# Loading of the x tiles in a raw Bass field-pair projection kernel: DRAM layout, split by rows over three issuing queues, and the semaphores that count the parts

A Trainium2 kernel in raw Bass, reviewed for correctness before it was run.

## The reference

~~~python
import numpy as np
import jax
import jax.numpy as jnp
def _softmax(x, axis=-1):
    return jax.nn.softmax(x, axis=axis)
def _gelu(x):
    return jax.nn.gelu(x, approximate=True)
def _silu(x):
    return jax.nn.silu(x)
def _sigmoid(x):
    return jax.nn.sigmoid(x)
def _layernorm(x, axis=-1, eps=1e-05):
    m = jnp.mean(x, axis=axis, keepdims=True)
    v = jnp.var(x, axis=axis, keepdims=True)
    return (x - m) / jnp.sqrt(v + eps)
def _scatter_add(tgt, idx, src, axis=0):
    return tgt.at[idx].add(src)
def _segment_sum(src, seg, n):
    return jax.ops.segment_sum(src, seg, n)
kernel_name = 'mk_rec_standalone_d1_rec_r8_19b5a3'
def setup_inputs(seed: int=0):
    np.random.seed(seed)
    _w = jnp.asarray
    def _rec_inputs():
        import jax
        import jax.numpy as jnp
        _rk = jax.random.key(seed)
        r_x = 7.22013e-05 + 1.00017 * jax.random.normal(jax.random.fold_in(_rk, 1), (2048, 32, 64), jnp.float32)
        return r_x
    r_x = _rec_inputs()
    def _L0_rec_setup():
        import jax, jax.numpy as jnp
        import numpy as np
        from itertools import combinations
        NUM_FIELDS = 32
        INPUT_DIM = 64
        BATCH = 512
        PAIRS = np.array(list(combinations(range(NUM_FIELDS), 2)), dtype=np.int32)
        key = jax.random.key(seed)
        k1, k2 = jax.random.split(key)
        x = jax.random.normal(k1, (BATCH, NUM_FIELDS, INPUT_DIM), dtype=jnp.float32)
        W = jax.random.normal(k2, (PAIRS.shape[0], INPUT_DIM, INPUT_DIM), dtype=jnp.float32) * 0.05
        return {'x': x, 'W': W}
    _L0_rec_all = _L0_rec_setup()
    _L0_rec_in = {k: v for k, v in _L0_rec_all.items() if k in ('W',)}
    del _L0_rec_all
    return {'r_x': r_x, 'L0_rec_W': _L0_rec_in['W']}
def reference(r_x, L0_rec_W):
    import jax
    import jax.numpy as jnp
    def _L0_rec_ref(x, W):
        import jax, jax.numpy as jnp
        import numpy as np
        from itertools import combinations
        NUM_FIELDS = 32
        INPUT_DIM = 64
        BATCH = 512
        PAIRS = np.array(list(combinations(range(NUM_FIELDS), 2)), dtype=np.int32)
        pi = jnp.asarray(PAIRS[:, 0])
        pj = jnp.asarray(PAIRS[:, 1])
        xi = x[:, pi, :]
        xj = x[:, pj, :]
        proj = jnp.einsum('bpd,pod->bpo', xi, W)
        return proj * xj
    y = _L0_rec_ref(r_x, L0_rec_W)
    return y
_drawn_inputs = setup_inputs
def setup_inputs(seed=0):
    import zlib
    import numpy as np
    out = dict(_drawn_inputs(seed))
    spreads = {}
    factors = {}
    for name, (base, spread) in spreads.items():
        noise = np.random.default_rng([zlib.crc32(name.encode()), seed]).standard_normal(out[name].shape)
        drawn = base * np.exp(spread * noise) if base else spread * noise
        out[name] = jnp.asarray(drawn.astype(out[name].dtype))
    for name, factor in factors.items():
        out[name] = (out[name] * factor).astype(out[name].dtype)
    return out
~~~

## The kernel before

This version passed the check below.

~~~python
from contextlib import ExitStack
import concourse.bass as bass
from concourse import mybir
F32 = mybir.dt.float32
ALU = mybir.AluOpType
ACT = mybir.ActivationFunctionType
P = 128
BANK = 512
UNIT = 2 * BANK
TURN_BEFORE = 10
LOAD_BEFORE = 3
WARM_UP = 16
MERGED = [[0, 1], [2, 3], [4, 5, 6], [7, 8, 9, 10]]
DMA_SCRATCH = 1024
def pair_index(i, j, fields):
    return i * (2 * fields - i - 1) // 2 + (j - i - 1)
def plan(fields, dim):
    fit = UNIT // dim
    steps, groups = [], []
    for i in range(0, fields // 2, 2):
        cut = fit if fields - 1 - i > fit + fit // 2 else fit // 2
        groups.append([len(steps), len(steps) + 1])
        steps.append(([(i, i + 1, cut)], [(i + 1, i + 2, cut)]))
        steps.append(([(i, i + 1 + cut, fields - 1 - i - cut)], [(i + 1, i + 2 + cut, fields - 2 - i - cut)]))
    def whole(*of):
        return [(i, i + 1, fields - 1 - i) for i in of]
    groups += [[len(steps), len(steps) + 1], [len(steps) + 2, len(steps) + 3], [len(steps) + 4]]
    steps += [(whole(16), whole(17)), (whole(18), whole(19)), (whole(20), whole(21)), (whole(22), whole(23)),
              (whole(24, 30, 26, 28), whole(25, 29, 27))]
    return steps, groups
def w_columns(fields, dim):
    at, ends = {}, [0, 0]
    for i in range(fields - 1):
        at[i] = ends[i % 2]
        ends[i % 2] += (fields - 1 - i) * dim
    return at, ends
def place(segments, dim):
    at, places = 0, []
    for _, _, n in segments:
        if at % BANK + n * dim > BANK and n * dim <= BANK:
            at = -(-at // BANK) * BANK
        places.append(at)
        at += n * dim
    assert at <= UNIT
    return places
class Tile:
    def __init__(self, number, parity, half, last=False):
        self.number, self.parity, self.half, self.last = number, parity, half, last
        self.first = isinstance(number, int) and number == 0
def field_pair_project(nc, x, w, ident, out, fields, dim):
    batch = x.shape[0]
    tiles = batch // P
    steps, groups = plan(fields, dim)
    w_at, w_ends = w_columns(fields, dim)
    assert 2 * dim == P and fields == 32 and tiles % 2 == 0 and tiles >= 4
    assert all(2 * c == fields * dim for c in (UNIT,))
    whole_tile = list(range(TURN_BEFORE)) + ["turn"] + list(range(TURN_BEFORE, len(steps)))
    last_tile = list(range(len(steps)))
    per_tile = len(whole_tile) // 2
    assert len(whole_tile) % 2 == 0
    def items(tile):
        for n, item in enumerate(last_tile if tile.last else whole_tile):
            yield item, (1 + n) % 2, tile.number * per_tile + (1 + n) // 2
    pool_steps = [s for s in range(len(steps) - 1) if s % 3 != 2]
    group_of = {s: g for g, group in enumerate(groups) for s in group}
    def group_range(g):
        segments = [seg for s in groups[g] for unit in steps[s] for seg in unit]
        first = min(pair_index(i, j, fields) for i, j, _ in segments)
        assert sum(n for _, _, n in segments) == max(
            pair_index(i, j, fields) + n for i, j, n in segments) - first
        return first, sum(n for _, _, n in segments)
    slot_of = [next(k for k, merged in enumerate(MERGED) if g in merged) for g in range(len(groups))]
    slots = len(MERGED)
    slot_range = [(group_range(m[0])[0], sum(group_range(g)[1] for g in m)) for m in MERGED]
    ends = {s: max(w_at[i] + (j - i - 1 + n) * dim for i, j, n in steps[s][0]) for s in range(len(steps))}
    w_cuts = [0, BANK] + [ends[s] for s in range(0, 4)] + [ends[s] for s in (5, 7, 9, 11, 13, 15)] + [
        w_ends[1], w_ends[0]]
    assert w_cuts == sorted(set(w_cuts))
    def w_needed(segments):
        to = max(w_at[i] + (j - i - 1 + n) * dim for i, j, n in segments)
        return next(c for c in range(len(w_cuts) - 1) if w_cuts[c + 1] >= to)
    def every_tile(emit):
        for t in range(tiles):
            emit(Tile(t, t % 2, t // 2, last=t == tiles - 1))
    def each_tile(eng, emit):
        emit(Tile(0, 0, 0))
        with eng.Fori(0, (tiles - 2) // 2) as t:
            emit(Tile(2 * t + 1, 1, t))
            emit(Tile(2 * t + 2, 0, t + 1))
        emit(Tile(tiles - 1, 1, tiles // 2 - 1, last=True))
    with ExitStack() as ctx:
        def sb(name, shape, dt=F32):
            return ctx.enter_context(nc.sbuf_tensor(name, shape, dt))
        def sem(name):
            return ctx.enter_context(nc.semaphore(name))
        w_sb = sb("w_sb", [P, w_ends[0]])
        x_sb = [sb(f"x_sb{h}", [P, fields * dim]) for h in range(2)]
        x_t = [sb(f"x_t{h}", [P, fields // 2, P]) for h in range(2)]
        ident_sb = sb("ident_sb", [P, P])
        staged = [sb(f"staged{k}", [P, n * dim]) for k, (_, n) in enumerate(slot_range)]
        proj = [[ctx.enter_context(nc.psum_tensor(f"proj{b}{h}", [P, UNIT], F32)) for h in range(2)]
                for b in range(2)]
        ident_loaded = sem("ident_loaded")
        x_first_loaded = [sem(f"x_first_loaded{h}") for h in range(2)]
        x_loaded = [sem(f"x_loaded{h}") for h in range(2)]
        w_loaded = [sem(f"w_loaded{c}") for c in range(len(w_cuts) - 1)]
        filled = [[sem(f"filled{b}{h}") for h in range(2)] for b in range(2)]
        emptied = [[sem(f"emptied{b}{h}") for h in range(2)] for b in range(2)]
        pool_scaled = [sem(f"pool_scaled{g}") for g in range(len(groups))]
        stored = [sem(f"stored{k}") for k in range(slots)]
        block = ctx.enter_context(nc.Block())
        def slot_free(eng, tile, k):
            if not tile.first:
                eng.wait_ge(stored[k], 16 * (tile.number + len(MERGED[k]) - 1))
        def staged_part(s, i, j, n):
            k = slot_of[group_of[s]]
            to = (pair_index(i, j, fields) - slot_range[k][0]) * dim
            return staged[k][:, to:to + n * dim]
        @block.sync
        def _(sp):
            def emit(tile):
                where = {item: (b, use) for item, b, use in items(tile)}
                fine = tile.first or tile.last
                for these in [[g] for g in range(len(groups))] if fine else MERGED:
                    k, g = slot_of[these[0]], these[-1]
                    first, n = group_range(these[0])[0], sum(group_range(h)[1] for h in these)
                    pooled = [h for h in these if any(s in pool_steps for s in groups[h])]
                    if pooled and these[0] == 0:
                        sp.wait_ge(pool_scaled[pooled[-1]], tile.number + 1)
                    b, use = where[groups[g][-1]]
                    sp.wait_ge(emptied[b][groups[g][-1] not in pool_steps], use + 1)
                    if pooled and these[0] > 0:
                        sp.wait_ge(pool_scaled[pooled[-1]], tile.number + 1)
                    at = (first - slot_range[k][0]) * dim
                    sp.dma_start(out[bass.ds(tile.number * P, P), first * dim:(first + n) * dim],
                                 staged[k][:, at:at + n * dim]).then_inc(stored[k], 16)
            half = fields * dim // 2
            sp.dma_start(x_sb[0][:, 0:half], x[0:P, 0:half]).then_inc(x_first_loaded[0], 16)
            sp.dma_start(w_sb[:, w_cuts[0]:w_cuts[1]], w[:, w_cuts[0]:w_cuts[1]]).then_inc(w_loaded[0], 16)
            sp.dma_start(x_sb[0][:, half:], x[0:P, half:]).then_inc(x_first_loaded[1], 16)
            for c in range(1, len(w_cuts) - 2):
                sp.dma_start(w_sb[:, w_cuts[c]:w_cuts[c + 1]], w[:, w_cuts[c]:w_cuts[c + 1]]
                             ).then_inc(w_loaded[c], 16)
            c = len(w_cuts) - 2
            sp.dma_start(w_sb[0:dim, w_cuts[c]:w_cuts[c + 1]], w[0:dim, w_cuts[c]:w_cuts[c + 1]]
                         ).then_inc(w_loaded[c], 16)
            sp.dma_start(x_sb[1][:], x[P:2 * P, :]).then_inc(x_loaded[1], 16)
            every_tile(emit)
            for k in range(slots):
                sp.wait_ge(stored[k], 16 * (tiles - 2 + 2 * len(MERGED[k])))
        @block.gpsimd
        def _(pool):
            def emit(tile):
                for item, b, use in items(tile):
                    if item not in pool_steps:
                        continue
                    for i, j, n in steps[item][1]:
                        product = staged_part(item, i, j, n)
                        pool.wait_ge(emptied[b][1], use + 1)
                        last = nc.gpsimd.tensor_tensor(
                            product, product, x_sb[tile.parity][:, j * dim:(j + n) * dim], ALU.mult)
                    g = group_of[item]
                    if item == max(s for s in groups[g] if s in pool_steps):
                        last.then_inc(pool_scaled[g], 1)
            every_tile(emit)
        @block.scalar
        def _(act):
            act.dma_start(ident_sb[:], ident).then_inc(ident_loaded, 16)
            def turned_out(b, use, to):
                for h in range(2):
                    act.wait_ge(filled[b][h], use + 1)
                    nc.scalar.activation(x_t[to][:, h * (UNIT // P):(h + 1) * (UNIT // P), :].rearrange(
                        "p k b -> p (k b)"), proj[b][h][:], ACT.Copy).then_inc(emptied[b][h], 1)
            def load_x(tile):
                _, b, use = list(items(Tile(tile.number - 1, 1 - tile.parity, None)))[-1]
                act.wait_ge(emptied[b][1], use + 1)
                act.wait_ge(pool_scaled[group_of[pool_steps[-1]]], tile.number)
                act.dma_start(x_sb[1 - tile.parity][:], x[bass.ds((tile.number + 1) * P, P), :]
                              ).then_inc(x_loaded[1 - tile.parity], 16)
            def emit(tile):
                for item, b, use in items(tile):
                    if item == LOAD_BEFORE and not tile.first and not tile.last:
                        load_x(tile)
                    if item == "turn":
                        turned_out(b, use, 1 - tile.parity)
                    elif item in pool_steps:
                        (i, j, n), = steps[item][1]
                        k = slot_of[group_of[item]]
                        if item == min(s for s in pool_steps if slot_of[group_of[s]] == k):
                            slot_free(act, tile, k)
                        act.wait_ge(filled[b][1], use + 1)
                        nc.scalar.activation(staged_part(item, i, j, n), proj[b][1][:, 0:n * dim],
                                             ACT.Copy).then_inc(emptied[b][1], 1)
            turned_out(0, 0, 0)
            every_tile(emit)
        @block.tensor
        def _(pe):
            def turn(b, of, h):
                for n in range(UNIT // P):
                    k = h * (UNIT // P) + n
                    last = nc.tensor.transpose(proj[b][h][:, n * P:(n + 1) * P],
                                               x_sb[of][:, k * P:(k + 1) * P], ident_sb[:])
                last.then_inc(filled[b][h], 1)
            def pieces(segments):
                for (i, j, n), at in zip(segments, place(segments, dim)):
                    col, left = w_at[i] + (j - i - 1) * dim, n * dim
                    while left:
                        width = min(left, BANK - at % BANK)
                        yield i, col, at, width
                        at, col, left = at + width, col + width, left - width
            def project(tile, s, b, use):
                if tile.first:
                    for h in range(2):
                        pe.wait_ge(w_loaded[w_needed(steps[s][h])], 16)
                for h in range(2):
                    if not (tile.first and use == 0):
                        pe.wait_ge(emptied[b][h], use)
                    half = slice(h * dim, (h + 1) * dim)
                    for i, col, at, width in pieces(steps[s][h]):
                        last = nc.tensor.matmul(
                            proj[b][h][:, at:at + width], x_t[tile.parity][half, i // 2, :],
                            w_sb[half, col:col + width], start=True, stop=True)
                    last.then_inc(filled[b][h], 1)
            def emit(tile):
                for item, b, use in items(tile):
                    if item == "turn":
                        pe.wait_ge(x_loaded[1 - tile.parity], 16 * tile.half + 16)
                        for h in range(2):
                            pe.wait_ge(emptied[b][h], use)
                            turn(b, 1 - tile.parity, h)
                    else:
                        project(tile, item, b, use)
            pe.wait_ge(ident_loaded, 16)
            for _ in range(WARM_UP):
                nc.tensor.transpose(proj[1][0][:, 0:P], ident_sb[:], ident_sb[:])
            for h in range(2):
                pe.wait_ge(x_first_loaded[h], 16)
                turn(0, 0, h)
            for h in range(2):
                pe.wait_ge(emptied[0][h], 1)
            each_tile(pe, emit)
        @block.vector
        def _(dve):
            def emit(tile):
                if tile.first:
                    for h in range(2):
                        dve.wait_ge(x_first_loaded[h], 16)
                for item, b, use in items(tile):
                    if item == "turn":
                        continue
                    k = slot_of[group_of[item]]
                    if item == groups[MERGED[k][0]][0]:
                        slot_free(dve, tile, k)
                    for h in range(2):
                        if h and item in pool_steps:
                            continue
                        dve.wait_ge(filled[b][h], use + 1)
                        segments = steps[item][h]
                        for (i, j, n), at in zip(segments, place(segments, dim)):
                            last = nc.vector.tensor_tensor(
                                staged_part(item, i, j, n), proj[b][h][:, at:at + n * dim],
                                x_sb[tile.parity][:, j * dim:(j + n) * dim], ALU.mult)
                        last.then_inc(emptied[b][h], 1)
            every_tile(emit)
def kernel(r_x, L0_rec_W):
    import numpy as np
    import concourse.bacc as bacc
    from concourse.bass_utils import run_bass_kernel_spmd
    batch, fields, dim = r_x.shape
    pairs = L0_rec_W.shape[0]
    w_turned = np.asarray(L0_rec_W).transpose(2, 0, 1).reshape(dim, pairs * dim)
    columns = [[], []]
    for i in range(fields - 1):
        first = pair_index(i, i + 1, fields) * dim
        columns[i % 2].append(w_turned[:, first:first + (fields - 1 - i) * dim])
    halves = [np.concatenate(c, axis=1) for c in columns]
    w = np.zeros((2 * dim, halves[0].shape[1]), np.float32)
    for h in range(2):
        w[h * dim:(h + 1) * dim, :halves[h].shape[1]] = halves[h]
    arrays = {
        "x_dram": np.ascontiguousarray(r_x).reshape(batch, fields * dim),
        "w_dram": w,
        "ident_dram": np.eye(P, dtype=np.float32),
    }
    nc = bacc.Bacc("TRN2", target_bir_lowering=False, num_devices=1,
                   dynamic_dma_scratch_size=DMA_SCRATCH)
    aps = [nc.dram_tensor(n, a.shape, F32, kind="ExternalInput").ap() for n, a in arrays.items()]
    out = nc.dram_tensor("out_dram", (batch, pairs * dim), F32, kind="ExternalOutput").ap()
    field_pair_project(nc, *aps, out, fields, dim)
    r = run_bass_kernel_spmd(nc, [arrays], core_ids=[0])
    return r.results[0]["out_dram"].reshape(batch, pairs, dim)
~~~

## The change

The change moves the steady-state loads of x off ScalarE's queue and spreads their rows over the GpSimd and ScalarE queues, with the second tile split between SP and GpSimd. Row counts such as `X_ROWS = (120, 1, 7)` and `IN_STEP` are chosen to steer how the row parts fall on the DMA engines. x is stored in DRAM as two column halves, so each row moves as two 4 KiB runs. Separate semaphores count the parts, TensorE waits for all of them before it transposes a tile, and the descriptor scratch grows to serve the GpSimd DMAs.

~~~diff
--- before.py
+++ after.py
@@ -10,9 +10,13 @@
 TURN_BEFORE = 10
 LOAD_BEFORE = 3
 WARM_UP = 16
 MERGED = [[0, 1], [2, 3], [4, 5, 6], [7, 8, 9, 10]]
-DMA_SCRATCH = 1024
+DMA_SCRATCH = 2048
+LEFT_OUT = 4
+IN_STEP = LEFT_OUT + 1
+X_ROWS = (120, 1, 7)
+X_LAST_ROWS = (105, 16 - LEFT_OUT, 7 + LEFT_OUT)
 def pair_index(i, j, fields):
     return i * (2 * fields - i - 1) // 2 + (j - i - 1)
 def plan(fields, dim):
     fit = UNIT // dim
@@ -47,9 +51,9 @@
     def __init__(self, number, parity, half, last=False):
         self.number, self.parity, self.half, self.last = number, parity, half, last
         self.first = isinstance(number, int) and number == 0
 def field_pair_project(nc, x, w, ident, out, fields, dim):
-    batch = x.shape[0]
+    batch = x.shape[1]
     tiles = batch // P
     steps, groups = plan(fields, dim)
     w_at, w_ends = w_columns(fields, dim)
     assert 2 * dim == P and fields == 32 and tiles % 2 == 0 and tiles >= 4
@@ -81,8 +85,18 @@
         return next(c for c in range(len(w_cuts) - 1) if w_cuts[c + 1] >= to)
     def every_tile(emit):
         for t in range(tiles):
             emit(Tile(t, t % 2, t // 2, last=t == tiles - 1))
+    def x_rows_of(row, rows):
+        return x[:, row:row + rows, :].rearrange("h r c -> r h c")
+    def halves(rows):
+        return rows.rearrange("r (h c) -> r h c", h=2)
+    def x_rows(tile):
+        if not tile.parity:
+            return (P,), 0
+        of = X_LAST_ROWS if tile.number == tiles - 3 else X_ROWS
+        assert sum(of) == P
+        return of[:-1], of[-1]
     def each_tile(eng, emit):
         emit(Tile(0, 0, 0))
         with eng.Fori(0, (tiles - 2) // 2) as t:
             emit(Tile(2 * t + 1, 1, t))
@@ -101,9 +115,12 @@
         proj = [[ctx.enter_context(nc.psum_tensor(f"proj{b}{h}", [P, UNIT], F32)) for h in range(2)]
                 for b in range(2)]
         ident_loaded = sem("ident_loaded")
         x_first_loaded = [sem(f"x_first_loaded{h}") for h in range(2)]
+        x_second_loaded = sem("x_second_loaded")
+        x_in_step = sem("x_in_step")
         x_loaded = [sem(f"x_loaded{h}") for h in range(2)]
+        x_rest_loaded = sem("x_rest_loaded")
         w_loaded = [sem(f"w_loaded{c}") for c in range(len(w_cuts) - 1)]
         filled = [[sem(f"filled{b}{h}") for h in range(2)] for b in range(2)]
         emptied = [[sem(f"emptied{b}{h}") for h in range(2)] for b in range(2)]
         pool_scaled = [sem(f"pool_scaled{g}") for g in range(len(groups))]
@@ -134,25 +151,40 @@
                     at = (first - slot_range[k][0]) * dim
                     sp.dma_start(out[bass.ds(tile.number * P, P), first * dim:(first + n) * dim],
                                  staged[k][:, at:at + n * dim]).then_inc(stored[k], 16)
             half = fields * dim // 2
-            sp.dma_start(x_sb[0][:, 0:half], x[0:P, 0:half]).then_inc(x_first_loaded[0], 16)
+            sp.dma_start(x_sb[0][:, 0:half], x[0, 0:P, :]).then_inc(x_first_loaded[0], 16)
             sp.dma_start(w_sb[:, w_cuts[0]:w_cuts[1]], w[:, w_cuts[0]:w_cuts[1]]).then_inc(w_loaded[0], 16)
-            sp.dma_start(x_sb[0][:, half:], x[0:P, half:]).then_inc(x_first_loaded[1], 16)
+            sp.dma_start(x_sb[0][:, half:], x[1, 0:P, :]).then_inc(x_first_loaded[1], 16)
             for c in range(1, len(w_cuts) - 2):
                 sp.dma_start(w_sb[:, w_cuts[c]:w_cuts[c + 1]], w[:, w_cuts[c]:w_cuts[c + 1]]
                              ).then_inc(w_loaded[c], 16)
             c = len(w_cuts) - 2
             sp.dma_start(w_sb[0:dim, w_cuts[c]:w_cuts[c + 1]], w[0:dim, w_cuts[c]:w_cuts[c + 1]]
                          ).then_inc(w_loaded[c], 16)
-            sp.dma_start(x_sb[1][:], x[P:2 * P, :]).then_inc(x_loaded[1], 16)
+            for row, rows in ((0, P - 16), (P - 16, 16 - IN_STEP)):
+                sp.dma_start(halves(x_sb[1][row:row + rows, :]), x_rows_of(P + row, rows)
+                             ).then_inc(x_second_loaded, 16)
             every_tile(emit)
             for k in range(slots):
                 sp.wait_ge(stored[k], 16 * (tiles - 2 + 2 * len(MERGED[k])))
         @block.gpsimd
         def _(pool):
+            def load_x(tile):
+                _, b, use = list(items(Tile(tile.number - 1, 1 - tile.parity, None)))[-1]
+                pool.wait_ge(emptied[b][1], use + 1)
+                pool.wait_ge(pool_scaled[group_of[pool_steps[-1]]], tile.number)
+                row = 0
+                for rows in x_rows(tile)[0]:
+                    pool.dma_start(halves(x_sb[1 - tile.parity][row:row + rows, :]),
+                                   x_rows_of((tile.number + 1) * P + row, rows)
+                                   ).then_inc(x_loaded[1 - tile.parity], 16)
+                    row += rows
+            pool.dma_start(halves(x_sb[1][P - IN_STEP:, :]), x_rows_of(2 * P - IN_STEP, IN_STEP)).then_inc(x_in_step, 16)
             def emit(tile):
                 for item, b, use in items(tile):
+                    if item == LOAD_BEFORE and not tile.first and not tile.last:
+                        load_x(tile)
                     if item not in pool_steps:
                         continue
                     for i, j, n in steps[item][1]:
                         product = staged_part(item, i, j, n)
@@ -170,18 +202,19 @@
                 for h in range(2):
                     act.wait_ge(filled[b][h], use + 1)
                     nc.scalar.activation(x_t[to][:, h * (UNIT // P):(h + 1) * (UNIT // P), :].rearrange(
                         "p k b -> p (k b)"), proj[b][h][:], ACT.Copy).then_inc(emptied[b][h], 1)
-            def load_x(tile):
+            def load_x_rest(tile):
                 _, b, use = list(items(Tile(tile.number - 1, 1 - tile.parity, None)))[-1]
                 act.wait_ge(emptied[b][1], use + 1)
                 act.wait_ge(pool_scaled[group_of[pool_steps[-1]]], tile.number)
-                act.dma_start(x_sb[1 - tile.parity][:], x[bass.ds((tile.number + 1) * P, P), :]
-                              ).then_inc(x_loaded[1 - tile.parity], 16)
+                rows = x_rows(tile)[1]
+                act.dma_start(halves(x_sb[1 - tile.parity][P - rows:, :]),
+                              x_rows_of((tile.number + 2) * P - rows, rows)).then_inc(x_rest_loaded, 16)
             def emit(tile):
                 for item, b, use in items(tile):
-                    if item == LOAD_BEFORE and not tile.first and not tile.last:
-                        load_x(tile)
+                    if item == LOAD_BEFORE and not tile.first and not tile.last and x_rows(tile)[1]:
+                        load_x_rest(tile)
                     if item == "turn":
                         turned_out(b, use, 1 - tile.parity)
                     elif item in pool_steps:
                         (i, j, n), = steps[item][1]
@@ -223,9 +256,16 @@
                     last.then_inc(filled[b][h], 1)
             def emit(tile):
                 for item, b, use in items(tile):
                     if item == "turn":
-                        pe.wait_ge(x_loaded[1 - tile.parity], 16 * tile.half + 16)
+                        if tile.first:
+                            pe.wait_ge(x_second_loaded, 32)
+                            pe.wait_ge(x_in_step, 16)
+                        elif tile.parity:
+                            pe.wait_ge(x_loaded[0], 32 * tile.half + 32)
+                            pe.wait_ge(x_rest_loaded, 16 * tile.half + 16)
+                        else:
+                            pe.wait_ge(x_loaded[1], 16 * tile.half)
                         for h in range(2):
                             pe.wait_ge(emptied[b][h], use)
                             turn(b, 1 - tile.parity, h)
                     else:
@@ -277,9 +317,10 @@
     w = np.zeros((2 * dim, halves[0].shape[1]), np.float32)
     for h in range(2):
         w[h * dim:(h + 1) * dim, :halves[h].shape[1]] = halves[h]
     arrays = {
-        "x_dram": np.ascontiguousarray(r_x).reshape(batch, fields * dim),
+        "x_dram": np.ascontiguousarray(
+            np.asarray(r_x).reshape(batch, 2, fields * dim // 2).transpose(1, 0, 2)),
         "w_dram": w,
         "ident_dram": np.eye(P, dtype=np.float32),
     }
     nc = bacc.Bacc("TRN2", target_bir_lowering=False, num_devices=1,
~~~

## The check

The check is the build for the chip, then a run in the instruction-level simulator with its race detector on. The run must end, and the outputs must be finite and agree with the reference within bounds. The ways it can end:

A. it passes
B. a data race: two accesses to the same memory (SBUF, PSUM or DRAM) that nothing orders, a PSUM bank conflict among them
C. a semaphore race: a wait that different increments can meet, or an increment or clear that is not ordered with a wait and can change what the wait sees
D. deadlock or hang: instructions wait on each other for ever, whether the build finds the cycle, the simulator stops, or the run times out
E. NaN or inf turns up in an output or on the way
F. wrong values: finite, but they differ from the reference by more than the check allows
G. a read of memory that was never written or still holds another tile's data, or an access out of bounds
H. the build refuses the kernel: no space, an operand or instruction that the hardware rules do not allow, or a check of the builder such as low-precision accumulation
I. the chip stops the program with an error

## The review, before the run

The shape is 2048 x 32 x 64, so `tiles` = 16, `len(steps)` = 21 and `per_tile` = 11. Only TensorE runs a `Fori`; all other engines are unrolled with integer tile numbers.

**Row coverage.**
- Tile 1: SP writes rows 0..111 and 112..122, since `16 - IN_STEP` = 11. Pool writes 123..127 from DRAM rows `2 * P - IN_STEP` onward. The parts are complete and disjoint.
- Odd tiles: Pool writes 120 + 1 rows. ScalarE writes the last 7, from `(tile.number + 2) * P - rows`, which is the right source row.
- Tile 13 (`tiles - 3`): 105 + 12 + 11 = 128, and ScalarE starts at row 117.
- Even tiles: Pool writes all 128 rows and ScalarE skips, because `x_rows(tile)[1]` is 0.

**Layout.** The host array is `(batch, 2, 1024)` transposed to `(2, batch, 1024)`. Both DMA sides are `[r, 2, 1024]`, and `r (h c)` puts half h at column 1024h. `x[0, 0:P, :]` and `x[1, 0:P, :]` match the two first loads. `batch = x.shape[1]` is updated. The SBUF side steps partitions only in dim 0, including for the one-row part.

**Counts against waits.**
- Tile 0: `x_second_loaded` reaches 32 from two DMAs and `x_in_step` reaches 16.
- Odd t: `x_loaded[0]` gains 32 per odd tile. The wait `32 * tile.half + 32` is 32 at t=1 and 224 at t=13, after 7 loads. `x_rest_loaded` gains 16 and is awaited at `16 * tile.half + 16`.
- Even t: `x_loaded[1]` gains 16. `16 * tile.half` is 16 at t=2 and 112 at t=14. The tile-1 load no longer counts here, so dropping the `+ 16` is right.

**Shared semaphores.** Every wait on a two-DMA semaphore asks for the full sum, so no partial mix can meet it. The next load on `x_loaded[0]` waits for `emptied` of the preceding tile's last item. That item lies after TensorE's previous wait, so later increments cannot fill an earlier count.

**Overwriting `x_sb[1 - parity]`.** Both `load_x` and `load_x_rest` keep the two old guards. `wait_ge(emptied[b][1], use + 1)` is for step 20 of the preceding tile, which VectorE executes last. `wait_ge(pool_scaled[group_of[pool_steps[-1]]], tile.number)` covers GpSimd's last product, step 19. TensorE's earlier transposes precede those through `filled`. GpSimd's steps 0 and 1 of the current tile read `x_sb[parity]`, the other buffer.

**New data reaching readers.** TensorE waits for all parts. VectorE follows through `filled`, and GpSimd through ScalarE's `emptied`. Every part enters that chain.

**ScalarE without a load on even tiles.** Its writes to `staged` are guarded by `slot_free`, and those to `x_t` by `filled` from transposes that follow the old projections. Neither relied on the removed waits.

**Deadlock.** GpSimd loads before item 3. It needs items of the preceding tile and items 0 and 1 of this one, all before the turn ahead of item 10. Its wait on its own `pool_scaled` concerns work already issued. ScalarE's odd-tile wait is the old one. No cycle appears.

**SBUF space.** Per partition: `w_sb` 65536, `x_sb` 16384, `x_t` 16384, `ident_sb` 512 and `staged` 496·256 = 126976 bytes, 225792 in total. With 2048 of scratch this is 227840 of 229376, leaving 1536 bytes for small constants.

**Descriptor scratch.** At 16 B per descriptor, 2048 bytes hold 128 per ring partition. The 128-row load needs about 8·2 + 1 = 17 per engine. These are the kernel's first GpSimd DMAs, so the earlier pass says nothing about this ring.

**Unchanged:** PSUM use, matmul flags, fp32 arithmetic and stores. No read of unwritten bytes was found.

The place that deserves the least trust is the GpSimd queue's descriptor ring together with the thin SBUF margin. Both close by the arithmetic above.

Chances: A 0.87, B 0.03, C 0.02, D 0.02, E 0.00, F 0.01, G 0.01, H 0.03, I 0.01.
Forecast: A

## The result

The version passed the check. It also gave the right result on a Trainium2 chip.

## Which parts matter

Each of these was run through the same check:

- the change without its part at lines 147 to 155 (from `sp.dma_start(x_sb[1][:], x[P:2 * P, :]).then_inc(x_loaded[1], 16)`) of the kernel before: was refused by the build ("IndexError: slice (Some(128), Some(256), None) for dimension 0 is out of range [0, 2] for [2, 2048, 1024] /   line 315, in kernel: field_pair_project(nc, *aps, out, fields, dim) /   line 136, in field_pair_project: @block.sync")
- the change without its part at lines 227 to 281 (from `pe.wait_ge(x_loaded[1 - tile.parity], 16 * tile.half + 16)`) of the kernel before: was refused by the build ("IndexError: too many indices for AP: access pattern is 2-dimensional, but 3 were indexed /   line 322, in kernel: field_pair_project(nc, *aps, out, fields, dim) /   line 136, in field_pair_project: @block.sync")

## Why

The riskiest change is that one tile of x now arrives through several queues, so the reader must wait for every part.

**Odd trips.** At t = 1, 3, ..., 13 GpSimd issues two DMAs on `x_loaded[0]` and ScalarE one on `x_rest_loaded`. TensorE waits with `pe.wait_ge(x_loaded[0], 32 * tile.half + 32)` and `pe.wait_ge(x_rest_loaded, 16 * tile.half + 16)`.
- The first wait is 32 at t = 1 and 224 at t = 13, which is seven loads of 32.
- Keeping `16 * tile.half + 16` on `x_loaded[0]` would let one of the two DMAs, or a mix of both, pass the wait at t = 1.
- Dropping the second wait would leave the last 7 rows (11 at t = 13) unordered with the transposes. Neither slip was run.

**Even trips.** `pe.wait_ge(x_loaded[1], 16 * tile.half)` is 16 at t = 2 and 112 at t = 14, which is seven loads of 16. Tile 1's data now counts on `x_second_loaded` and `x_in_step`, so the old `+ 16` has to go. With it, TensorE at the turn of tile 2 would wait for 32. The second 16 comes from GpSimd before item 3 of tile 4. That load needs tile 3's last item emptied, which TensorE fills only after tile 2's turn. That would be a deadlock (not run).

**Tile 0.** The waits of 32 and 16 equal two SP DMAs and one GpSimd DMA. Rows 112 + 11 + 5 make 128. The later splits, 120 + 1 + 7 and 105 + 12 + 11, also make 128. The `assert sum(of) == P` guards the later splits but not tile 1's; `P - 16` and `16 - IN_STEP` carry that one.

**Overwriting the old buffer.** `load_x` on GpSimd and `load_x_rest` on ScalarE both keep two guards.
- `emptied[b][1]` at `use + 1` is VectorE's step 20 of the tile before.
- `pool_scaled[group_of[pool_steps[-1]]]` at `tile.number` is GpSimd's step 19 of that tile.

The second guard looks redundant on GpSimd's own queue. It is what waits for the products to complete, since a DMA issued from that queue runs on the DMA engines.

**Semaphore reuse.** The next increment of `x_loaded[0]` comes two tiles later, behind step 20 of the tile between. TensorE reaches that step after its earlier wait, so no later increment can meet an earlier wait.

**Progress.** GpSimd now blocks before item 3. It waits for the tile before and for its own earlier products, and nothing in that chain needs a later GpSimd instruction.

**Layout.** The host array, the indices and `batch = x.shape[1]` must change together.
- With the old load at `sp.dma_start(x_sb[1][:], x[P:2 * P, :])` left in, the build refused the slice as out of range for `[2, 2048, 1024]`.
- Without the later part, which holds both TensorE's waits and the host array, the build refused three indices on a 2-dimensional pattern. The kernel's asserts did not stop that run first because `fields * dim` and the batch are both 2048, so `x.shape[1]` still gave 16 tiles.

**What is not settled.** Both runs with a part left out stopped at indexing, so they test no wait and no count. The ordering rests on the code and on the whole version passing. SBUF closes by count, 225792 bytes of tensors plus 2048 of scratch against 229376. Whether the old scratch of 1024 would also have served the GpSimd DMAs was not run.

## On a chip

The version also gave the right result on a Trainium2 chip, but other timings of the DMAs stay open, and so does any gain in speed, for which no time is shown. That completion counts are safe only at the full sum when two DMAs in flight share a semaphore rests on the Trainium skill's "DMA: Bandwidth & Descriptors"; that this kernel waits for full sums rests on the code.

## The review in hindsight

The review was right. The step that decided it was counting increments against waits for all three kinds of trip, above all "The tile-1 load no longer counts here, so dropping the `+ 16` is right", together with "Every wait on a two-DMA semaphore asks for the full sum, so no partial mix can meet it."

One step claimed more than it had. "Both close by the arithmetic above" treats the descriptor ring as settled from 16 bytes per descriptor and about 17 descriptors per engine. Nothing shown says how `dynamic_dma_scratch_size` is divided among rings and engines, nor how many of the GpSimd DMAs can be outstanding at once. That place was closed by the run rather than by the count. The SBUF half of the sentence does hold as arithmetic.

## What to carry to other kernels

When one load is split over several DMAs or queues, list every part with its rows and its semaphore, then check that the reader waits for the full sum of each on the first, second and last trip, and that increments of the next load on the same semaphore cannot fill the earlier count; here that load cannot start before that wait has passed. The Trainium skill's DMA page says that an intermediate value does not tell which bytes have landed. When a prologue load moves to its own semaphore, recompute the constant in the steady-state wait. When a DRAM layout changes, change the host array and every index together; here one old index left in, and the old host array under the new indices, were each refused by the build.
